# A change to a kernel

A Trainium2 kernel in raw Bass. Each change is traced through the code before it is run; then its result is given, and at the end why.

## The inputs

From the reference program:

~~~python
kernel_name = 'mk_perceiver_d1_seqx_r2_e166c1'
~~~

The reference program's inputs, by name, type and shape:

~~~text
x: float32 [4, 128, 512]
ctx_1024: float32 [4, 2048, 512]
L0_xattn_Wq: float32 [512, 512]
L0_xattn_bq: float32 [512]
L0_xattn_Wk: float32 [512, 512]
L0_xattn_bk: float32 [512]
L0_xattn_Wv: float32 [512, 512]
L0_xattn_bv: float32 [512]
L0_xattn_Wo: float32 [512, 512]
L0_xattn_bo: float32 [512]
L0_attn_w_qkv: float32 [1536, 512]
L0_attn_b_qkv: float32 [1536]
L0_ffn_Wr: float32 [512, 8]
L0_ffn_br: float32 [8]
L0_ffn_W1: float32 [8, 512, 1024]
L0_ffn_b1: float32 [8, 1024]
L0_ffn_W2: float32 [8, 1024, 512]
L0_ffn_b2: float32 [8, 512]
~~~

## The kernel

This version passes the check below. Parts that the changes do not touch are left out, as marked.

~~~python
import concourse.bass as bass
from concourse import mybir
from contextlib import ExitStack
F32 = mybir.dt.float32
F32R = mybir.dt.float32r
I32 = mybir.dt.int32
U32 = mybir.dt.uint32
ALU = mybir.AluOpType
ACT = mybir.ActivationFunctionType
AX = mybir.AxisListType.X
P = 128
NB, L, D = 4, 128, 512
S = 2048
H, DH = 16, 32
E, F = 8, 1024
C = D // P
G = 4
SB = 256
BLK = S // SB
TPB = SB // P
T = S // P
HALF = 64
J = F // P
SCALE = float(DH) ** -0.5
EPS = 1e-5
OVER = (NB * L - 1) // P
STEPS = E + OVER
def program(nc, x, ctx_t, wq, bq, wk, bk, wv, bv, wo, bo, wqkv_t, bqk, bv2, wr, br, w1, b1, w2, b2, out):
    es = ExitStack()
    with es:
        heads_d = nc.dram_tensor("local_heads", (NB, H, L, DH), F32, kind="Internal").ap()
        slots_x = nc.dram_tensor("slots_x", (STEPS * P, D), F32, kind="Internal").ap()
        slots_y = nc.dram_tensor("slots_y", (STEPS * P, D), F32, kind="Internal").ap()
        top = [-(-nc.sbuf_base // 32) * 32]
        at = {}
        def place(name, shape, dt, offset=None):
            size = 4
            for k in shape[1:]:
                size *= k
            if offset is None:
                offset = top[0]
                top[0] += -(-size // 32) * 32
            at[name] = offset
            return nc.alloc_sbuf_tensor_at(name, list(shape), dt, offset=offset)
# ... lines 45 to 64 left out
        x_sb = place("x_sb", [P, NB, D], F32)
# ... lines 66 to 77 left out
        before = place("before", [P, P], F32)
        ones = place("ones", [P, P], F32)
# ... lines 80 to 95 left out
        mean_all = place("mean_all", [P, NB], F32)
        rstd_all = place("rstd_all", [P, NB], F32)
        logits = place("logits", [P, NB, E], F32)
        assert top[0] <= nc.sbuf_usable_end, (top[0], nc.sbuf_usable_end)
        wkv_raw = place("wkv_raw", [P, 2, C, D], F32, at["e_sb"])
# ... lines 101 to 106 left out
        high = [at["w2_2"] + 4 * J * D]
        def over(name, shape, dt=F32):
            size = 4
            for k in shape[1:]:
                size *= k
            t = place(name, shape, dt, high[0])
            high[0] += -(-size // 32) * 32
            assert high[0] <= at["wo_sb"]
            return t
        b1_sb = [over(f"b1_{i}", [P, J]) for i in range(3)]
        b2_sb = [over(f"b2_{i}", [P, D]) for i in range(3)]
        xs = [over(f"xs_{i}", [P, D]) for i in range(3)]
        y_sb = [over(f"y_{i}", [P, D]) for i in range(2)]
        xs_t = over("xs_t", [P, C, P])
        h_sb = over("h_sb", [P, F])
        h_t = over("h_t", [P, J, P])
        xf = over("xf", [P, NB, D])
        yg = over("yg", [P, NB, D])
        oh = over("oh", [P, NB, E])
        oh_idx = over("oh_idx", [P, NB, E])
        iota_e = over("iota_e", [P, E])
        r_a = over("r_a", [P, NB, E])
        r_b = over("r_b", [P, NB, E])
        pref = over("pref", [P, 2, NB * E])
        base = over("base", [P, NB, E])
        cnt = over("cnt", [P, E])
        ov = over("ov", [P, 3, E])
        cum = over("cum", [P, 2, E])
        tok = over("tok", [P, 6, NB])
        slot_i = over("slot_i", [P, NB], I32)
        maxl = over("maxl", [P, NB])
        rp = over("rp", [P, NB])
        plan = over("plan", [P, 4])
        plan_i = over("plan_i", [P, 4], I32)
        def bank(name, shape):
            return es.enter_context(nc.psum_tensor(name, shape, F32))
        ps_proj = [bank(f"ps_proj{i}", [P, 512]) for i in range(2)]
        ps_s = [bank(f"ps_s{i}", [P, G, L]) for i in range(G)]
        ps_pv = bank("ps_pv", [P, G, L])
        ps_m = bank("ps_m", [P, 512])
        ps_m4 = ps_m[:, :].rearrange("p (g l) -> p g l", g=G)
        def sem(name):
            return es.enter_context(nc.semaphore(name))
        x0_in, x_in, wk_in, wv_in, wq_in, consts_in, late_in, wqkv_in, wo_in, bo_in = (sem(n) for n in (
            "x0_in", "x_in", "wk_in", "wv_in", "wq_in", "consts_in", "late_in", "wqkv_in", "wo_in", "bo_in"))
        ctx_in = [sem("ctx_in0"), sem("ctx_in1")]
        masks, consts_set = sem("masks"), sem("consts_set")
        zeroed, xs_zeroed = sem("zeroed"), sem("xs_zeroed")
        y_zeroed = sem("y_zeroed")
        dve_own, pool_own = sem("dve_own"), sem("pool_own")
        var_ready, rstd_ready, xn_ready, xt_done, xt_ready = (sem(n) for n in (
            "var_ready", "rstd_ready", "xn_ready", "xt_done", "xt_ready"))
        q_done, qf_ready, wkv_split, qd_ready, qd_zeroed = (sem(n) for n in (
            "q_done", "qf_ready", "wkv_split", "qd_ready", "qd_zeroed"))
        x_biased, kd_zeroed, p_zeroed, ot_done, ot_ready = (sem(n) for n in (
            "x_biased", "kd_zeroed", "p_zeroed", "ot_done", "ot_ready"))
        ctx_high = sem("ctx_high")
        pair_in = [sem("pair_in0"), sem("pair_in1")]
        ctx_split, k_done, v_done, k_ready, v_ready = (sem(n) for n in (
            "ctx_split", "k_done", "v_done", "k_ready", "v_ready"))
        s_done, max_done, exp_done, rz_ready, vs_ready, pv_done = (sem(n) for n in (
            "s_done", "max_done", "exp_done", "rz_ready", "vs_ready", "pv_done"))
        attn_ready, wo_done, x1n_ready, tr_done, tr_ready = (sem(n) for n in (
            "attn_ready", "wo_done", "x1n_ready", "tr_done", "tr_ready"))
        qkv2_done, qkv2_ready, s2_done, s2_read, s2_ready, p2_exp, p2_ready = (sem(n) for n in (
            "qkv2_done", "qkv2_ready", "s2_done", "s2_read", "s2_ready", "p2_exp", "p2_ready"))
        pt_done, pt_ready, o2_done, o2_read, heads_out, heads_in = (sem(n) for n in (
            "pt_done", "pt_ready", "o2_done", "o2_read", "heads_out", "heads_in"))
        lg_done, lg_taken, lg_ready = sem("lg_done"), sem("lg_taken"), sem("lg_ready")
        oh_ready, pref_done, plan_ready, xf_ready, scattered = (sem(n) for n in (
            "oh_ready", "pref_done", "plan_ready", "xf_ready", "scattered"))
        up_in = [sem("up_in0"), sem("up_in1")]
        down_in = [sem("down_in0"), sem("down_in1")]
        xs_in = [sem("xs_in0"), sem("xs_in1")]
        y_out = [sem("y_out0"), sem("y_out1")]
        xst_done, xst_ready, h_done, h_ready, ht_done, ht_ready, y_done, y_ready = (sem(n) for n in (
            "xst_done", "xst_ready", "h_done", "h_ready", "ht_done", "ht_ready", "y_done", "y_ready"))
        o_w_in, o_xs_in = sem("o_w_in"), sem("o_xs_in")
        gathered, out_ready, stored = sem("gathered"), sem("out_ready"), sem("stored")
        block = es.enter_context(nc.Block())
        DVE_CHAIN = 31
        def wait(eng, s, value):
            if not isinstance(value, int) or value > 0:
                eng.wait_ge(s, value)
        FIRST, AFTER = -TPB - 1, T - TPB - 1
        AT_WO, AT_X1, AT_Q, AT_K, AT_V, AT_S, AT_P, AT_O, AT_X2, AT_LG = 2, 3, 4, 5, 6, 7, 13, 21, 25, 25
        AT_SUM, AT_X2_IN = 12, 23
        AT_NORM = {2: 1, 8: 2, 14: 3}
        AT_BIAS = 20
        @block.sync
        def _(sp):
            sp.dma_start(x_sb[:, 0, :], x[0]).then_inc(x0_in, 16)
            sp.dma_start(wkv_raw[:, 0], wk.rearrange("(c p) n -> p c n", p=P)).then_inc(wk_in, 16)
            def load_ctx(n, b):
                wait(sp, v_done, n * T + TPB * (b - 1))
                sp.dma_start(ctx_raw[:, b % 2, :], ctx_t[n, b]).then_inc(ctx_in[b % 2], 16)
            def load_pairs(n, b, tiles=range(TPB)):
                for i in tiles:
                    if i:
                        wait(sp, s_done, n * T * G + (TPB * b + i - 1) * G)
                    else:
                        sp.wait_ge(k_ready, n * 2 * BLK + 2 * b + 2)
                    for pair in range(2):
# ... lines 210 to 213 left out
            def local_heads(n):
                sp.wait_ge(o2_read, n + 1)
                sp.dma_start(heads_d[n].rearrange("h t d -> t h d"),
                             o2[:, :].rearrange("t (h d) -> t h d", d=DH)).then_inc(heads_out, 16)
                sp.wait_ge(heads_out, n * 16 + 16)
                sp.dma_start(mixed[:, :], heads_d[n].rearrange("h t d -> (h t d)").rearrange("(p c) -> p c", c=D)
                             ).then_inc(heads_in, 16)
# ... lines 221 to 226 left out
            sp.dma_start(bv_row[:, :], bv.partition_broadcast(P)).then_inc(consts_in, 16)
            sp.dma_start(x_sb[:, 1:NB, :], x[1:NB].rearrange("n t d -> t n d")).then_inc(x_in, 16)
            load_pairs(0, 0)
            sp.dma_start(bo_row[:, :], bo.partition_broadcast(P)).then_inc(bo_in, 16)
# ... lines 231 to 257 left out
            def load_up(s, e, arrived):
                sp.dma_start(w1_sb[s][:, :, :], w1[e].rearrange("(c p) h -> p c h", p=P)).then_inc(arrived, 16)
                sp.dma_start(b1_sb[s][:, :], b1[e]).then_inc(arrived, 16)
            def load_down(s, e, arrived):
                sp.dma_start(w2_sb[s][:, :, :], w2[e].rearrange("(j p) d -> p j d", p=P)).then_inc(arrived, 16)
                sp.dma_start(b2_sb[s][:, :], b2[e].partition_broadcast(P)).then_inc(arrived, 16)
            def load_slots(s, i, arrived):
                sp.dma_start(xs[s][:, :], slots_x[i * P:(i + 1) * P, :] if isinstance(i, int)
                             else slots_x.rearrange("(i p) d -> i p d", p=P)[i]).then_inc(arrived, 16)
            sp.wait_ge(v_done, NB * T)
            sp.wait_ge(s_done, NB * T * G)
# ... lines 269 to 275 left out
            load_slots(1, 1, xs_in[1])
            sp.wait_ge(plan_ready, 1)
            n_over = sp.value_load(plan_i[0:1, OVER:OVER + 1], min_val=0, max_val=OVER)
            with sp.If(n_over > 0):
                e = sp.value_load(plan_i[0:1, 0:1], min_val=0, max_val=E - 1)
                load_up(2, e, o_w_in)
                load_down(2, e, o_w_in)
# ... lines 283 to 286 left out
                    sp.wait_ge(ht_ready, 4 * i + 2 * s - 2)
                    load_up(s, 2 * i + s, up_in[s])
                    load_slots(s, 2 * i + s, xs_in[s])
                    sp.wait_ge(y_ready, 2 * i + s - 1)
                    load_down(s, 2 * i + s, down_in[s])
            with sp.If(n_over > 1):
                with sp.Fori(1, n_over) as i:
                    sp.wait_ge(y_ready, i + E)
                    e = sp.value_load(plan_i[0:1, bass.ds(i, 1)], min_val=0, max_val=E - 1)
                    load_up(2, e, o_w_in)
                    load_down(2, e, o_w_in)
                    load_slots(2, i + E, o_xs_in)
            sp.wait_ge(out_ready, 1)
            sp.dma_start(out.rearrange("n t d -> t n d"), yg[:, :, :]).then_inc(stored, 16)
            sp.wait_ge(stored, 16)
        @block.gpsimd
        def _(pool):
            nc.gpsimd.memset(ident[:, :], 0.0).then_inc(pool_own, 1)
            nc.gpsimd.memset(ones[:, :], 1.0).then_inc(pool_own, 1)
            nc.gpsimd.memset(power[:, :], -0.5).then_inc(pool_own, 1)
            pool.wait_ge(pool_own, 3)
            nc.gpsimd.affine_select(out=ident[:, :], in_=ident[:, :], compare_op=ALU.not_equal, fill=1.0,
                                    base=0, pattern=[[-1, P]], channel_multiplier=1).then_inc(masks, 1)
            nc.gpsimd.affine_select(out=before[:, :], in_=ones[:, :], compare_op=ALU.is_gt, fill=0.0,
                                    base=0, pattern=[[1, P]], channel_multiplier=-1).then_inc(masks, 1)
            def inverse_root(k):
                pool.wait_ge(var_ready, k + 1)
                nc.gpsimd.tensor_tensor(out=rstd[:, :], in0=var_eps[:, :], in1=power[:, :], op=ALU.pow
                                        ).then_inc(rstd_ready, 1)
# ... lines 316 to 318 left out
            def split_low(n, b):
                wait(pool, ctx_high, n * BLK + b + 1)
                nc.gpsimd.tensor_tensor(out=ctx_lo[:, b % 2, :], in0=ctx_raw[:, b % 2, :],
                                        in1=ctx_hi[:, b % 2, :].bitcast(F32), op=ALU.subtract
                                        ).then_inc(ctx_split, 1)
            def scale_v(n, t):
                pool.wait_ge(v_ready, n * T + t + 1)
                pool.wait_ge(rz_ready, n * T + t + 1)
                wait(pool, pv_done, n * T + t - 1)
                nc.gpsimd.tensor_tensor(
                    out=v_scaled[:, t % 2, :].rearrange("p (h d) -> p h d", d=DH),
                    in0=v_raw[:, t % 4, :].rearrange("p (h d) -> p h d", d=DH),
                    in1=rz[:, t % 2, :].unsqueeze(2).to_broadcast([P, H, DH]), op=ALU.mult).then_inc(vs_ready, 1)
            def batch(n, first):
                if first < 0:
                    split_low(n, 0)
# ... lines 335 to 367 left out
            pool.wait_ge(y_zeroed, 16)
            pool.wait_ge(xf_ready, 1)
            for n in range(NB):
                nc.gpsimd.indirect_dma_start(
                    out=slots_x, out_offset=bass.IndirectOffsetOnAxis(ap=slot_i[:, n:n + 1].bitcast(U32), axis=0),
                    in_=xf[:, n, :], in_offset=None).then_inc(scattered, 16)
            with pool.Fori(0, E // 2) as i:
                for s in range(2):
                    pool.wait_ge(y_ready, 2 * i + s + 1)
                    pool.dma_start(ys[2 * i + s], y_sb[s][:, :]).then_inc(y_out[s], 16)
            for s in range(2):
                pool.wait_ge(y_out[s], 16 * (E // 2 + 1))
            n_over = pool.value_load(plan_i[0:1, OVER:OVER + 1], min_val=0, max_val=OVER)
            with pool.If(n_over > 0):
                with pool.Fori(0, n_over) as i:
                    pool.wait_ge(y_ready, i + E + 1)
                    pool.dma_start(ys[i + E], y_sb[0][:, :]).then_inc(y_out[0], 16)
                    pool.wait_ge(y_out[0], i * 16 + 16 + 16 * (E // 2 + 1))
            for n in range(NB):
                nc.gpsimd.indirect_dma_start(
                    out=yg[:, n, :], out_offset=None, in_=slots_y,
                    in_offset=bass.IndirectOffsetOnAxis(ap=slot_i[:, n:n + 1].bitcast(U32), axis=0)
                ).then_inc(gathered, 16)
        @block.scalar
        def _(act):
            def exps(n, t):
                wait(act, pv_done, n * T + t - 1)
                for g in range(G):
                    act.wait_ge(max_done, n * T * G + t * G + g + 1)
                    for k in range(G):
                        h = G * g + k
                        last = nc.scalar.activation(e_sb[:, t % 2, h * L:(h + 1) * L], ps_s[g][:, k, :], ACT.Exp,
                                                    bias=nmax[:, t % 2, h:h + 1], scale=1.0,
                                                    accum_out=zsum[:, t % 2, h:h + 1])
                    last.then_inc(exp_done, 1)
            def split_high(n, b):
                act.wait_ge(ctx_in[b % 2], (n * (BLK // 2) + b // 2) * 16 + 16)
                wait(act, v_done, n * T + TPB * (b - 1))
                nc.scalar.activation(ctx_hi[:, b % 2, :], ctx_raw[:, b % 2, :], ACT.Copy).then_inc(ctx_high, 1)
            def local_exp(n):
                act.wait_ge(s2_ready, n + 1)
                nc.scalar.activation(s2[:, :, :], s2[:, :, :], ACT.Exp, scale=SCALE).then_inc(p2_exp, 1)
            def batch(n, first):
                if first < 0:
                    split_high(n, 0)
                for t in range(first, AFTER):
                    exps(n, t)
                    if t % 2 == 0 and t // 2 + 2 < BLK:
                        split_high(n, t // 2 + 2)
                    if first < 0 and t == AT_SUM // 2 - 1:
                        local_exp(n - 1)
            split_high(0, 0)
            split_high(0, 1)
            batch(0, 0)
            with act.Fori(1, NB) as n:
                batch(n, FIRST)
            for t in range(AFTER, T):
                exps(NB - 1, t)
            local_exp(NB - 1)
            act.wait_ge(lg_ready, 1)
            nc.scalar.activation(r_b[:, :, :], r_a[:, :, :], ACT.Exp).then_inc(lg_ready, 1)
            def take_h(k):
                for half in range(2):
                    act.wait_ge(h_done, 2 * k + half + 1)
                    if half == 0:
                        wait(act, ht_done, 2 * k)
                    nc.scalar.activation(h_sb[:, half * 512:(half + 1) * 512],
                                         ps_s[half][:, :, :].rearrange("p g l -> p (g l)"), ACT.Copy
                                         ).then_inc(h_ready, 1)
            take_h(0)
            with act.Fori(1, E) as k:
                take_h(k)
            n_over = act.value_load(plan_i[0:1, OVER:OVER + 1], min_val=0, max_val=OVER)
            with act.If(n_over > 0):
                with act.Fori(0, n_over) as i:
                    take_h(i + E)
        @block.vector
        def _(dve):
            own = [0, 0]
            def link(ins):
                own[1] += 1
                ins.then_inc(dve_own, 1)
                dve.wait_ge(dve_own, own[0] + own[1])
            def norm(row, k, ready):
# ... lines 452 to 458 left out
                dve.wait_ge(rstd_ready, k + 1)
                nc.vector.tensor_scalar(xn[:, :], xn[:, :], rstd[:, :], None, ALU.mult).then_inc(ready, 1)
            def take_xt(n):
                dve.wait_ge(xt_done, n + 1)
                wait(dve, q_done, n)
                nc.vector.tensor_copy(xn_t[:, :, :], ps_m4).then_inc(xt_ready, 1)
            def take_q(n):
                dve.wait_ge(q_done, n + 1)
                for g in range(G):
                    last = nc.vector.tensor_scalar(qf[:, g, n * L:(n + 1) * L], ps_m4[:, g, :], bq_col[:, g:g + 1],
                                                   SCALE, ALU.add, ALU.mult)
                last.then_inc(qf_ready, 1)
# ... lines 471 to 479 left out
            def split_weights(i, arrived, hi, lo):
                dve.wait_ge(arrived, 16)
                link(nc.vector.tensor_copy(hi[:, :, :], wkv_raw[:, i]))
                nc.vector.tensor_tensor(lo[:, :, :], wkv_raw[:, i], hi[:, :, :].bitcast(F32), ALU.subtract
                                        ).then_inc(wkv_split, 1)
            def queries(n):
                wait(dve, s_done, n * T * G)
                dve.wait_ge(qd_zeroed, 2)
                dve.wait_ge(qf_ready, n + 1) if isinstance(n, int) else dve.wait_ge(qf_ready, NB)
                for k in range(G):
                    r = slice(DH * k, DH * (k + 1))
# ... lines 491 to 516 left out
            def take_v(n, t):
                dve.wait_ge(v_done, n * T + t + 1)
                wait(dve, vs_ready, n * T + t - 3)
                nc.vector.tensor_tensor(v_raw[:, t % 4, :], ps_proj[t % 2][:, :], bv_row[:, :], ALU.add
                                        ).then_inc(v_ready, 1)
            def maxima(n, t):
                for g in range(G):
                    dve.wait_ge(s_done, n * T * G + t * G + g + 1)
                    nc.vector.tensor_reduce(nmax[:, t % 2, G * g:G * (g + 1)], ps_s[g][:, :, :], AX, ALU.max,
                                            negate=True).then_inc(max_done, 1)
            def sums(n, t):
                dve.wait_ge(exp_done, n * T * G + (t + 1) * G)
                nc.vector.reciprocal(rz[:, t % 2, :], zsum[:, t % 2, :]).then_inc(rz_ready, 1)
            def take_attn(n):
                dve.wait_ge(xs_zeroed, 16 * STEPS)
                dve.wait_ge(y_zeroed, 16)
                dve.wait_ge(y_out[0], 16)
                dve.wait_ge(y_out[1], 16)
                dve.wait_ge(pv_done, n * T + T)
                nc.vector.tensor_copy(attn_t[:, :, :], ps_pv[:, :, :]).then_inc(attn_ready, 1)
            def local(n, place):
                row = cur[:, :]
                last_batch = isinstance(n, int)
                def in_bank(g):
                    return ps_s[g][:, :, :] if last_batch else ps_m4
# ... lines 542 to 587 left out
                def take_p(g):
                    dve.wait_ge(pt_done, n * G + g + 1)
                    nc.vector.tensor_copy(p_t_last[:, g] if last_batch else p_t[:, :, :], in_bank(g)
                                          ).then_inc(pt_ready, 1)
                def take_heads(g):
                    dve.wait_ge(o2_done, n * G + g + 1)
                    nc.vector.tensor_copy(attn_t[:, g, :], in_bank(g)[:, 0, :]).then_inc(ot_ready, 1)
# ... lines 595 to 616 left out
                if place == AT_LG:
                    dve.wait_ge(lg_done, n + 1)
                    nc.vector.tensor_tensor(logits[:, n, :], ps_m[:, 0:E], br_row[:, :], ALU.add).then_inc(lg_taken, 1)
            def batch(n, first):
                for t in range(first, AFTER):
                    b = t // 2 + 1
# ... lines 623 to 642 left out
            def chain(value, used):
                own[0], own[1] = value, used
            dve.wait_ge(x0_in, 16)
            norm(x_sb[:, 0, :], 0, xn_ready)
            split_weights(0, wk_in, wk_hi, wk_lo)
            take_xt(0)
# ... lines 649 to 658 left out
                chain((n - 1) * DVE_CHAIN + start, 0)
                batch(n, FIRST)
                assert own[1] == DVE_CHAIN, own
            chain(start + (NB - 1) * DVE_CHAIN, 0)
            for t in range(AFTER, T):
                maxima(NB - 1, t)
                sums(NB - 1, t - 1)
                if t == AFTER:
                    take_v(NB - 1, T - 2)
                    take_v(NB - 1, T - 1)
            sums(NB - 1, T - 1)
            take_attn(NB - 1)
            for place in range(2 * AFTER):
                local(NB - 1, place)
            dve.wait_ge(lg_taken, NB)
            link(nc.vector.tensor_reduce(maxl[:, :], logits[:, :, :], AX, ALU.max))
            wide = maxl[:, :].unsqueeze(2).to_broadcast([P, NB, E])
            nc.vector.tensor_tensor(r_a[:, :, :], logits[:, :, :], wide, ALU.subtract).then_inc(lg_ready, 1)
            link(nc.vector.tensor_tensor(oh[:, :, :], logits[:, :, :], wide, ALU.is_ge))
            for e in range(E):
                last = nc.vector.memset(iota_e[:, e:e + 1], float(e - E))
            link(last)
            iota_w = iota_e[:, :].unsqueeze(1).to_broadcast([P, NB, E])
            link(nc.vector.tensor_tensor(oh_idx[:, :, :], oh[:, :, :], iota_w, ALU.mult))
            link(nc.vector.tensor_reduce(maxl[:, :], oh_idx[:, :, :], AX, ALU.min))
            nc.vector.tensor_tensor(oh[:, :, :], iota_w, wide, ALU.is_equal).then_inc(oh_ready, 1)
            dve.wait_ge(lg_ready, 2)
            link(nc.vector.tensor_reduce(tok[:, 0, :], r_b[:, :, :], AX, ALU.add))
            link(nc.vector.reciprocal(rp[:, :], tok[:, 0, :]))
            dve.wait_ge(pref_done, 1)
            nc.vector.tensor_copy(pref[:, 0, :], ps_proj[0][:, 0:NB * E])
            link(nc.vector.tensor_copy(pref[:, 1, :], ps_proj[0][:, NB * E:2 * NB * E]))
            whole = pref[:, 1, :].rearrange("p (n e) -> p n e", e=E)
            link(nc.vector.memset(base[:, 0, :], 0.0))
            for n in range(1, NB):
                link(nc.vector.tensor_tensor(base[:, n, :], base[:, n - 1, :], whole[:, n - 1, :], ALU.add))
            link(nc.vector.tensor_tensor(cnt[:, :], base[:, NB - 1, :], whole[:, NB - 1, :], ALU.add))
            link(nc.vector.tensor_tensor(base[:, :, :], base[:, :, :],
                                         pref[:, 0, :].rearrange("p (n e) -> p n e", e=E), ALU.add))
            link(nc.vector.tensor_tensor(oh_idx[:, :, :], oh[:, :, :], base[:, :, :], ALU.mult))
            link(nc.vector.tensor_reduce(tok[:, 1, :], oh_idx[:, :, :], AX, ALU.add))
            for i in range(OVER):
                last = nc.vector.tensor_scalar(ov[:, i, :], cnt[:, :], float((i + 1) * P), None, ALU.is_gt)
            link(last)
            link(nc.vector.tensor_tensor(ov[:, 0, :], ov[:, 0, :], ov[:, 1, :], ALU.add))
            link(nc.vector.tensor_tensor(ov[:, 0, :], ov[:, 0, :], ov[:, 2, :], ALU.add))
            link(nc.vector.tensor_copy(cum[:, 0, 0:1], ov[:, 0, 0:1]))
            for e in range(1, E):
                link(nc.vector.tensor_tensor(cum[:, 0, e:e + 1], cum[:, 0, e - 1:e], ov[:, 0, e:e + 1], ALU.add))
            link(nc.vector.tensor_tensor(cum[:, 1, :], cum[:, 0, :], ov[:, 0, :], ALU.subtract))
            for i in range(OVER):
                link(nc.vector.tensor_scalar(ov[:, 1, :], cum[:, 0, :], float(i), None, ALU.is_le))
                link(nc.vector.tensor_reduce(plan[:, i:i + 1], ov[:, 1, :], AX, ALU.add))
            link(nc.vector.tensor_scalar(plan[:, 0:OVER], plan[:, 0:OVER], float(E - 1), None, ALU.min))
            link(nc.vector.tensor_copy(plan[:, OVER:OVER + 1], cum[:, 0, E - 1:E]))
            link(nc.vector.tensor_scalar(iota_e[:, :], iota_e[:, :], float(E), float(P), ALU.add, ALU.mult))
            link(nc.vector.tensor_tensor(oh_idx[:, :, :], oh[:, :, :], iota_w, ALU.mult))
            link(nc.vector.tensor_reduce(tok[:, 2, :], oh_idx[:, :, :], AX, ALU.add))
            link(nc.vector.tensor_tensor(oh_idx[:, :, :], oh[:, :, :],
                                         cum[:, 1, :].unsqueeze(1).to_broadcast([P, NB, E]), ALU.mult))
            link(nc.vector.tensor_reduce(tok[:, 3, :], oh_idx[:, :, :], AX, ALU.add))
            link(nc.vector.tensor_scalar(tok[:, 3, :], tok[:, 3, :], float(E - 1), float(P), ALU.add, ALU.mult))
            link(nc.vector.tensor_tensor(tok[:, 3, :], tok[:, 3, :], tok[:, 2, :], ALU.subtract))
            link(nc.vector.tensor_scalar(tok[:, 4, :], tok[:, 1, :], float(P), None, ALU.is_ge))
            link(nc.vector.tensor_tensor(tok[:, 3, :], tok[:, 3, :], tok[:, 4, :], ALU.mult))
            link(nc.vector.tensor_tensor(tok[:, 3, :], tok[:, 3, :], tok[:, 2, :], ALU.add))
            link(nc.vector.tensor_tensor(tok[:, 3, :], tok[:, 3, :], tok[:, 1, :], ALU.add))
            link(nc.vector.tensor_copy(slot_i[:, :], tok[:, 3, :]))
            nc.vector.tensor_copy(plan_i[:, :], plan[:, :]).then_inc(plan_ready, 1)
            for n in range(NB):
                last = nc.vector.tensor_scalar(xf[:, n, :], x_sb[:, n, :], mean_all[:, n:n + 1], rstd_all[:, n:n + 1],
                                               ALU.subtract, ALU.mult)
            last.then_inc(xf_ready, 1)
            def take_x(k):
                dve.wait_ge(xst_done, k + 1)
                nc.vector.tensor_copy(xs_t[:, :, :], ps_m4).then_inc(xst_ready, 1)
            def take_hidden(s, k, w, w_count):
                dve.wait_ge(w, w_count)
                for i in range(2):
                    dve.wait_ge(ht_done, 2 * k + i + 1)
                    for j in range(4 * i, 4 * i + 4):
                        last = nc.vector.tensor_scalar(h_t[:, j, :], ps_s[2 + i][:, j % 4, :], b1_sb[s][:, j:j + 1],
                                                       0.0, ALU.add, ALU.max)
                    last.then_inc(ht_ready, 1)
            def take_y(s, k, w, w_count, stores):
                dve.wait_ge(y_done, k + 1)
                dve.wait_ge(w, w_count)
                wait(dve, y_out[s % 2], stores)
                nc.vector.tensor_tensor(y_sb[s % 2][:, :], ps_pv[:, :, :].rearrange("p g l -> p (g l)"),
                                        b2_sb[s][:, :], ALU.add).then_inc(y_ready, 1)
            def step(s, k, i):
                take_x(k)
                if not isinstance(k, int) or k:
                    take_y(1 - s, k - 1, down_in[1 - s], (i + s) * 32, (i + s) * 16)
                take_hidden(s, k, up_in[s], i * 32 + 32)
            step(0, 0, 0)
            step(1, 1, 0)
            with dve.Fori(1, E // 2) as i:
                step(0, 2 * i, i)
                step(1, 2 * i + 1, i)
            take_y(1, E - 1, down_in[1], E // 2 * 32, E // 2 * 16)
            n_over = dve.value_load(plan_i[0:1, OVER:OVER + 1], min_val=0, max_val=OVER)
            with dve.If(n_over > 0):
                with dve.Fori(0, n_over) as i:
                    take_x(i + E)
                    take_hidden(2, i + E, o_w_in, i * 64 + 64)
                    take_y(2, i + E, o_w_in, i * 64 + 64, i * 16 + 16 * (E // 2 + 1))
            dve.wait_ge(gathered, 16 * NB)
            for n in range(NB):
                last = nc.vector.scalar_tensor_tensor(yg[:, n, :], yg[:, n, :], rp[:, n:n + 1], x_sb[:, n, :],
                                                      ALU.mult, ALU.add)
            last.then_inc(out_ready, 1)
        @block.tensor
        def _(pe):
            mm = nc.tensor.matmul
            pe.wait_ge(masks, 2)
            def transpose_xn(n):
                pe.wait_ge(xn_ready, n + 1)
                wait(pe, qf_ready, n)
                for c in range(C):
                    last = nc.tensor.transpose(ps_m4[:, c, :], xn[:, c * P:(c + 1) * P], ident[:, :])
                last.then_inc(xt_done, 1)
            def make_q(n):
                pe.wait_ge(xt_ready, n + 1)
                pe.wait_ge(wq_in, 16)
                for g in range(G):
                    for c in range(C):
                        last = mm(ps_m4[:, g, :], wq_sb[:, c, g * P:(g + 1) * P], xn_t[:, c, :], start=c == 0,
                                  stop=c == C - 1, skip_group_check=True)
                last.then_inc(q_done, 1)
            def prepare(place):
                if place - 2 in AT_NORM:
                    transpose_xn(AT_NORM[place - 2])
                if place - 3 in AT_NORM:
                    make_q(AT_NORM[place - 3])
# ... lines 794 to 808 left out
            def project_v(n, b):
                pe.wait_ge(wkv_split, 2)
                for i in range(TPB):
                    pe.wait_ge(k_ready, n * 2 * BLK + 2 * b + i + 1)
                    k = 0
                    for c in range(C):
                        rows = slice(c * SB + i * P, c * SB + (i + 1) * P)
                        for z, w in ((ctx_hi, wv_hi), (ctx_hi, wv_lo), (ctx_lo, wv_hi)):
                            last = mm(ps_proj[i][:, :], z[:, b % 2, rows], w[:, c, :], start=k == 0,
                                      stop=k == 3 * C - 1)
                            k += 1
                    last.then_inc(v_done, 1)
# ... lines 821 to 834 left out
            def weigh(n, t):
                pe.wait_ge(exp_done, n * T * G + (t + 1) * G)
                pe.wait_ge(vs_ready, n * T + t + 1)
                if t == 0:
                    wait(pe, attn_ready, n)
                for g in range(G):
                    for k in range(G):
                        h = G * g + k
                        last = mm(ps_pv[DH * k:DH * (k + 1), g, :], v_scaled[:, t % 2, h * DH:(h + 1) * DH],
                                  e_sb[:, t % 2, h * L:(h + 1) * L], start=t == 0 and g == 0, stop=t % T == T - 1,
                                  skip_group_check=True)
                last.then_inc(pv_done, 1)
            def local(n, place):
                last_batch = isinstance(n, int)
                def in_bank(g):
                    return ps_s[g][:, :, :] if last_batch else ps_m4
                if place == AT_WO:
                    pe.wait_ge(wo_in, 16)
                    pe.wait_ge(attn_ready, n + 1)
                    wait(pe, lg_taken, n)
                    for g in range(G):
                        last = mm(ps_m[:, :], attn_t[:, g, :], wo_sb[:, g, :], start=g == 0, stop=g == G - 1)
# ... lines 857 to 880 left out
                if AT_S <= place < AT_S + G:
# ... lines 882 to 884 left out
                    if g == 0:
                        pe.wait_ge(qkv2_ready, 3 * n + 3)
                    mm(in_bank(g).rearrange("p g l -> p (g l)"), q2t[:, g, :], kd[:, g, :], start=True, stop=True).then_inc(s2_done, 1)
                def transpose_p(g):
                    if g and not last_batch:
                        pe.wait_ge(ot_ready, n * G + g)
                    else:
                        pe.wait_ge(p2_ready, n + 1)
                    for k in range(G):
                        last = nc.tensor.transpose(in_bank(g)[:, k, :], p_pad[:, G * g + k, :], ident[:, :])
                    last.then_inc(pt_done, 1)
                def weigh_local(g):
                    pe.wait_ge(pt_ready, n * G + g + 1)
                    for k in range(G):
                        h = G * g + k
                        last = mm(in_bank(g)[DH * k:DH * (k + 1), 0, :], v2[:, h * DH:(h + 1) * DH],
                                  p_t_last[:, g, k, :] if last_batch else p_t[:, k, :], start=True, stop=True,
                                  skip_group_check=True)
                    last.then_inc(o2_done, 1)
# ... lines 904 to 916 left out
                if place == AT_LG:
# ... lines 918 to 920 left out
                    last.then_inc(lg_done, 1)
            def batch(n, first):
                for t in range(first, AFTER):
                    b = t // 2 + 1
                    scores(n, t)
                    if first < 0:
                        local(n - 1, 2 * t)
                    else:
                        prepare(2 * t)
                    project_v(n, b) if t % 2 else project_k(n, b)
                    if t or first:
                        weigh(n, t - 1)
                    if first < 0:
                        local(n - 1, 2 * t + 1)
                    else:
                        prepare(2 * t + 1)
            transpose_xn(0)
            project_k(0, 0)
            make_q(0)
            project_v(0, 0)
            batch(0, 0)
            with pe.Fori(1, NB) as n:
                batch(n, FIRST)
            for t in range(AFTER, T):
                scores(NB - 1, t)
                if t == AFTER:
                    project_v(NB - 1, BLK - 1)
                weigh(NB - 1, t - 1)
            weigh(NB - 1, T - 1)
            for place in range(2 * AFTER):
                local(NB - 1, place)
            pe.wait_ge(oh_ready, 1)
            flat = oh[:, :, :].rearrange("p n e -> p (n e)")
            mm(ps_proj[0][:, 0:NB * E], before[:, :], flat, start=True, stop=True, skip_group_check=True)
            mm(ps_proj[0][:, NB * E:2 * NB * E], ones[:, :], flat, start=True, stop=True, skip_group_check=True
               ).then_inc(pref_done, 1)
            def transpose_x(s, k, arrived, count):
                pe.wait_ge(arrived, count)
                wait(pe, xst_ready, k)
                for c in range(C):
                    last = nc.tensor.transpose(ps_m4[:, c, :], xs[s][:, c * P:(c + 1) * P], ident[:, :])
                last.then_inc(xst_done, 1)
            def up(s, k, arrived, count):
                pe.wait_ge(xst_ready, k + 1)
                pe.wait_ge(arrived, count)
                for half in range(2):
                    wait(pe, h_ready, 2 * k)
                    for c in range(C):
                        last = mm(ps_s[half][:, :, :].rearrange("p g l -> p (g l)"), xs_t[:, c, :],
                                  w1_sb[s][:, c, half * 512:(half + 1) * 512], start=c == 0, stop=c == C - 1)
                    last.then_inc(h_done, 1)
                for i in range(2):
# ... lines 973 to 976 left out
                    last.then_inc(ht_done, 1)
            def down(s, k, arrived, count):
                pe.wait_ge(arrived, count)
                wait(pe, y_ready, k)
                for j in range(J):
                    if j % 4 == 0:
                        pe.wait_ge(ht_ready, 2 * k + j // 4 + 1)
                    last = mm(ps_pv[:, :, :].rearrange("p g l -> p (g l)"), h_t[:, j, :], w2_sb[s][:, j, :],
                              start=j == 0, stop=j == J - 1)
                last.then_inc(y_done, 1)
            def step(s, k, i):
                transpose_x(s, k, xs_in[s], i * 16 + 16)
                if not isinstance(k, int) or k:
                    down(1 - s, k - 1, down_in[1 - s], (i + s) * 32)
                up(s, k, up_in[s], i * 32 + 32)
# ... lines 992 to 1003 left out
def kernel(x, ctx_1024, L0_xattn_Wq, L0_xattn_bq, L0_xattn_Wk, L0_xattn_bk, L0_xattn_Wv, L0_xattn_bv, L0_xattn_Wo,
# ... lines 1005 to 1022 left out
    for name, v in data.items():
        v = np.ascontiguousarray(v)
        arrays["in_" + name] = v
        args.append(nc.dram_tensor("in_" + name, v.shape, mybir.dt.from_np(v.dtype), kind="ExternalInput").ap())
    args.append(nc.dram_tensor("out_0", (NB, L, D), F32, kind="ExternalOutput").ap())
# ... lines 1028 to 1031 left out
~~~

## The check

Each version is built for the chip and then run in the instruction-level simulator with its race detector on. The run must end, and the outputs must be finite and agree with the reference within bounds. A version can fail by a data race, a semaphore race, a deadlock, NaN or inf, wrong values, a read of memory that it has not written, or a refusal by the build. The simulator fills memory that was never written with NaN and refuses most reads of bytes that still belong to an earlier tile.

## Change 1, to the kernel above

~~~diff
--- before.py
+++ after.py
@@ -122,17 +122,20 @@
         h_t = over("h_t", [P, J, P])
         xf = over("xf", [P, NB, D])
         yg = over("yg", [P, NB, D])
-        oh = over("oh", [P, NB, E])
+        oh = over("oh", [P, NB + 1, E])
         oh_idx = over("oh_idx", [P, NB, E])
         iota_e = over("iota_e", [P, E])
         r_a = over("r_a", [P, NB, E])
         r_b = over("r_b", [P, NB, E])
-        pref = over("pref", [P, 2, NB * E])
-        base = over("base", [P, NB, E])
-        cnt = over("cnt", [P, E])
-        ov = over("ov", [P, 3, E])
-        cum = over("cum", [P, 2, E])
-        tok = over("tok", [P, 6, NB])
+        over_cum = over("over_cum", [P, 2, E // 2 + E])
+        over_off = over("over_off", [P, E])
+        by_i = over("by_i", [P, OVER, E])
+        rank = over("rank", [P, NB])
+        chosen = over("chosen", [P, NB])
+        first_slot = over("first_slot", [P, NB])
+        beyond = over("beyond", [P, NB])
+        moved = over("moved", [P, NB])
+        esum = over("esum", [P, NB])
         slot_i = over("slot_i", [P, NB], I32)
         maxl = over("maxl", [P, NB])
         rp = over("rp", [P, NB])
@@ -182,7 +185,8 @@
         xst_done, xst_ready, h_done, h_ready, ht_done, ht_ready, y_done, y_ready = (sem(n) for n in (
             "xst_done", "xst_ready", "h_done", "h_ready", "ht_done", "ht_ready", "y_done", "y_ready"))
         o_w_in, o_xs_in = sem("o_w_in"), sem("o_xs_in")
-        gathered, out_ready, stored = sem("gathered"), sem("out_ready"), sem("stored")
+        gathered = [sem(f"gathered{n}") for n in range(NB)]
+        out_ready, stored = sem("out_ready"), sem("stored")
         block = es.enter_context(nc.Block())
         DVE_CHAIN = 31
         def wait(eng, s, value):
@@ -296,9 +300,10 @@
                     load_up(2, e, o_w_in)
                     load_down(2, e, o_w_in)
                     load_slots(2, i + E, o_xs_in)
-            sp.wait_ge(out_ready, 1)
-            sp.dma_start(out.rearrange("n t d -> t n d"), yg[:, :, :]).then_inc(stored, 16)
-            sp.wait_ge(stored, 16)
+            for n in range(NB):
+                sp.wait_ge(out_ready, n + 1)
+                sp.dma_start(out[n], yg[:, n, :]).then_inc(stored, 16)
+            sp.wait_ge(stored, NB * 16)
         @block.gpsimd
         def _(pool):
             nc.gpsimd.memset(ident[:, :], 0.0).then_inc(pool_own, 1)
@@ -387,7 +392,7 @@
                 nc.gpsimd.indirect_dma_start(
                     out=yg[:, n, :], out_offset=None, in_=slots_y,
                     in_offset=bass.IndirectOffsetOnAxis(ap=slot_i[:, n:n + 1].bitcast(U32), axis=0)
-                ).then_inc(gathered, 16)
+                ).then_inc(gathered[n], 16)
         @block.scalar
         def _(act):
             def exps(n, t):
@@ -668,67 +673,83 @@
                     take_v(NB - 1, T - 1)
             sums(NB - 1, T - 1)
             take_attn(NB - 1)
+            counts = ps_proj[0][:, 0:(NB + 1) * E].rearrange("p (n e) -> p n e", e=E)
+            some = NB - 1
+            idle = slice(0, some)
+            def wide(v, k):
+                return v.unsqueeze(2).to_broadcast([P, k, E])
+            def normed(n):
+                return nc.vector.tensor_scalar(xf[:, n, :], x_sb[:, n, :], mean_all[:, n:n + 1], rstd_all[:, n:n + 1],
+                                               ALU.subtract, ALU.mult)
+            def route_first():
+                nc.vector.memset(oh[:, some:, :], 0.0)
+                nc.vector.memset(over_cum[:, :, :], 0.0)
+                for e in range(E):
+                    last = nc.vector.memset(iota_e[:, e:e + 1], float(e - E))
+                link(last)
+                dve.wait_ge(lg_taken, some)
+                link(nc.vector.tensor_reduce(maxl[:, idle], logits[:, idle, :], AX, ALU.max))
+                nc.vector.tensor_tensor(r_a[:, idle, :], logits[:, idle, :], wide(maxl[:, idle], some), ALU.subtract)
+                link(nc.vector.tensor_tensor(oh[:, idle, :], logits[:, idle, :], wide(maxl[:, idle], some), ALU.is_ge))
+                iota_w = iota_e[:, :].unsqueeze(1).to_broadcast([P, some, E])
+                link(nc.vector.tensor_tensor(oh_idx[:, idle, :], oh[:, idle, :], iota_w, ALU.mult))
+                link(nc.vector.tensor_reduce(chosen[:, idle], oh_idx[:, idle, :], AX, ALU.min))
+                nc.vector.tensor_tensor(oh[:, idle, :], iota_w, wide(chosen[:, idle], some), ALU.is_equal
+                                        ).then_inc(oh_ready, 1)
+                for n in range(some):
+                    normed(n)
+                dve.wait_ge(pref_done, 1)
+                link(nc.vector.tensor_tensor(oh_idx[:, idle, :], oh[:, idle, :], counts[:, idle, :], ALU.mult))
+                link(nc.vector.tensor_reduce(rank[:, idle], oh_idx[:, idle, :], AX, ALU.add))
             for place in range(2 * AFTER):
+                if place == AT_X2_IN:
+                    route_first()
                 local(NB - 1, place)
             dve.wait_ge(lg_taken, NB)
-            link(nc.vector.tensor_reduce(maxl[:, :], logits[:, :, :], AX, ALU.max))
-            wide = maxl[:, :].unsqueeze(2).to_broadcast([P, NB, E])
-            nc.vector.tensor_tensor(r_a[:, :, :], logits[:, :, :], wide, ALU.subtract).then_inc(lg_ready, 1)
-            link(nc.vector.tensor_tensor(oh[:, :, :], logits[:, :, :], wide, ALU.is_ge))
-            for e in range(E):
-                last = nc.vector.memset(iota_e[:, e:e + 1], float(e - E))
+            mine = slice(some, NB)
+            link(nc.vector.tensor_reduce(maxl[:, mine], logits[:, some, :], AX, ALU.max))
+            link(nc.vector.scalar_tensor_tensor(oh_idx[:, some, :], logits[:, some, :], maxl[:, mine], iota_e[:, :],
+                                                ALU.is_ge, ALU.mult))
+            link(nc.vector.tensor_reduce(chosen[:, mine], oh_idx[:, some, :], AX, ALU.min))
+            nc.vector.tensor_scalar(oh[:, some, :], iota_e[:, :], chosen[:, mine], None, ALU.is_equal
+                                    ).then_inc(oh_ready, 1)
+            nc.vector.tensor_scalar(r_a[:, some, :], logits[:, some, :], maxl[:, mine], None, ALU.subtract
+                                    ).then_inc(lg_ready, 1)
+            nc.vector.tensor_scalar(first_slot[:, :], chosen[:, :], float(P), float(P * E), ALU.mult, ALU.add)
+            link(normed(some))
+            dve.wait_ge(pref_done, 2)
+            cum0, cum1, pad = over_cum[:, 0, :], over_cum[:, 1, :], E // 2
+            link(nc.vector.tensor_scalar(cum0[:, pad:], counts[:, NB, :], float(P), None, ALU.is_gt))
+            for i in range(1, OVER):
+                link(nc.vector.scalar_tensor_tensor(cum0[:, pad:], counts[:, NB, :], float((i + 1) * P),
+                                                    cum0[:, pad:], ALU.is_gt, ALU.add))
+            for k, (a, b) in enumerate(((cum0, cum1), (cum1, cum0), (cum0, cum1))):
+                reach = 1 << k
+                ins = nc.vector.tensor_tensor(b[:, pad:], a[:, pad:], a[:, pad - reach:pad - reach + E], ALU.add)
+                if k < 2:
+                    link(ins)
+            link(nc.vector.tensor_tensor(oh_idx[:, some, :], oh[:, some, :], counts[:, some, :], ALU.mult))
+            link(nc.vector.tensor_reduce(rank[:, mine], oh_idx[:, some, :], AX, ALU.add))
+            link(nc.vector.scalar_tensor_tensor(over_off[:, :], cum1[:, pad - 1:pad - 1 + E], -1.0, iota_e[:, :],
+                                                ALU.add, ALU.subtract))
+            nc.vector.tensor_tensor(first_slot[:, :], first_slot[:, :], rank[:, :], ALU.add)
+            nc.vector.tensor_scalar(beyond[:, :], rank[:, :], float(P), None, ALU.is_ge)
+            link(nc.vector.tensor_tensor(oh_idx[:, :, :], oh[:, 0:NB, :],
+                                         over_off[:, :].unsqueeze(1).to_broadcast([P, NB, E]), ALU.mult))
+            link(nc.vector.tensor_reduce(moved[:, :], oh_idx[:, :, :], AX, ALU.add))
+            link(nc.vector.scalar_tensor_tensor(moved[:, :], moved[:, :], float(P), beyond[:, :], ALU.mult, ALU.mult))
+            link(nc.vector.tensor_tensor(moved[:, :], moved[:, :], first_slot[:, :], ALU.add))
+            nc.vector.tensor_copy(slot_i[:, :], moved[:, :]).then_inc(xf_ready, 1)
+            for i in range(OVER):
+                last = nc.vector.tensor_scalar(by_i[:, i, :], cum1[:, pad:], float(i), None, ALU.is_le)
             link(last)
-            iota_w = iota_e[:, :].unsqueeze(1).to_broadcast([P, NB, E])
-            link(nc.vector.tensor_tensor(oh_idx[:, :, :], oh[:, :, :], iota_w, ALU.mult))
-            link(nc.vector.tensor_reduce(maxl[:, :], oh_idx[:, :, :], AX, ALU.min))
-            nc.vector.tensor_tensor(oh[:, :, :], iota_w, wide, ALU.is_equal).then_inc(oh_ready, 1)
+            link(nc.vector.tensor_reduce(plan[:, 0:OVER], by_i[:, :, :], AX, ALU.add))
+            nc.vector.tensor_copy(plan[:, OVER:OVER + 1], cum1[:, pad + E - 1:pad + E])
+            link(nc.vector.tensor_scalar(plan[:, 0:OVER], plan[:, 0:OVER], float(E - 1), None, ALU.min))
+            nc.vector.tensor_copy(plan_i[:, :], plan[:, :]).then_inc(plan_ready, 1)
             dve.wait_ge(lg_ready, 2)
-            link(nc.vector.tensor_reduce(tok[:, 0, :], r_b[:, :, :], AX, ALU.add))
-            link(nc.vector.reciprocal(rp[:, :], tok[:, 0, :]))
-            dve.wait_ge(pref_done, 1)
-            nc.vector.tensor_copy(pref[:, 0, :], ps_proj[0][:, 0:NB * E])
-            link(nc.vector.tensor_copy(pref[:, 1, :], ps_proj[0][:, NB * E:2 * NB * E]))
-            whole = pref[:, 1, :].rearrange("p (n e) -> p n e", e=E)
-            link(nc.vector.memset(base[:, 0, :], 0.0))
-            for n in range(1, NB):
-                link(nc.vector.tensor_tensor(base[:, n, :], base[:, n - 1, :], whole[:, n - 1, :], ALU.add))
-            link(nc.vector.tensor_tensor(cnt[:, :], base[:, NB - 1, :], whole[:, NB - 1, :], ALU.add))
-            link(nc.vector.tensor_tensor(base[:, :, :], base[:, :, :],
-                                         pref[:, 0, :].rearrange("p (n e) -> p n e", e=E), ALU.add))
-            link(nc.vector.tensor_tensor(oh_idx[:, :, :], oh[:, :, :], base[:, :, :], ALU.mult))
-            link(nc.vector.tensor_reduce(tok[:, 1, :], oh_idx[:, :, :], AX, ALU.add))
-            for i in range(OVER):
-                last = nc.vector.tensor_scalar(ov[:, i, :], cnt[:, :], float((i + 1) * P), None, ALU.is_gt)
-            link(last)
-            link(nc.vector.tensor_tensor(ov[:, 0, :], ov[:, 0, :], ov[:, 1, :], ALU.add))
-            link(nc.vector.tensor_tensor(ov[:, 0, :], ov[:, 0, :], ov[:, 2, :], ALU.add))
-            link(nc.vector.tensor_copy(cum[:, 0, 0:1], ov[:, 0, 0:1]))
-            for e in range(1, E):
-                link(nc.vector.tensor_tensor(cum[:, 0, e:e + 1], cum[:, 0, e - 1:e], ov[:, 0, e:e + 1], ALU.add))
-            link(nc.vector.tensor_tensor(cum[:, 1, :], cum[:, 0, :], ov[:, 0, :], ALU.subtract))
-            for i in range(OVER):
-                link(nc.vector.tensor_scalar(ov[:, 1, :], cum[:, 0, :], float(i), None, ALU.is_le))
-                link(nc.vector.tensor_reduce(plan[:, i:i + 1], ov[:, 1, :], AX, ALU.add))
-            link(nc.vector.tensor_scalar(plan[:, 0:OVER], plan[:, 0:OVER], float(E - 1), None, ALU.min))
-            link(nc.vector.tensor_copy(plan[:, OVER:OVER + 1], cum[:, 0, E - 1:E]))
-            link(nc.vector.tensor_scalar(iota_e[:, :], iota_e[:, :], float(E), float(P), ALU.add, ALU.mult))
-            link(nc.vector.tensor_tensor(oh_idx[:, :, :], oh[:, :, :], iota_w, ALU.mult))
-            link(nc.vector.tensor_reduce(tok[:, 2, :], oh_idx[:, :, :], AX, ALU.add))
-            link(nc.vector.tensor_tensor(oh_idx[:, :, :], oh[:, :, :],
-                                         cum[:, 1, :].unsqueeze(1).to_broadcast([P, NB, E]), ALU.mult))
-            link(nc.vector.tensor_reduce(tok[:, 3, :], oh_idx[:, :, :], AX, ALU.add))
-            link(nc.vector.tensor_scalar(tok[:, 3, :], tok[:, 3, :], float(E - 1), float(P), ALU.add, ALU.mult))
-            link(nc.vector.tensor_tensor(tok[:, 3, :], tok[:, 3, :], tok[:, 2, :], ALU.subtract))
-            link(nc.vector.tensor_scalar(tok[:, 4, :], tok[:, 1, :], float(P), None, ALU.is_ge))
-            link(nc.vector.tensor_tensor(tok[:, 3, :], tok[:, 3, :], tok[:, 4, :], ALU.mult))
-            link(nc.vector.tensor_tensor(tok[:, 3, :], tok[:, 3, :], tok[:, 2, :], ALU.add))
-            link(nc.vector.tensor_tensor(tok[:, 3, :], tok[:, 3, :], tok[:, 1, :], ALU.add))
-            link(nc.vector.tensor_copy(slot_i[:, :], tok[:, 3, :]))
-            nc.vector.tensor_copy(plan_i[:, :], plan[:, :]).then_inc(plan_ready, 1)
-            for n in range(NB):
-                last = nc.vector.tensor_scalar(xf[:, n, :], x_sb[:, n, :], mean_all[:, n:n + 1], rstd_all[:, n:n + 1],
-                                               ALU.subtract, ALU.mult)
-            last.then_inc(xf_ready, 1)
+            link(nc.vector.tensor_reduce(esum[:, :], r_b[:, :, :], AX, ALU.add))
+            nc.vector.reciprocal(rp[:, :], esum[:, :])
             def take_x(k):
                 dve.wait_ge(xst_done, k + 1)
                 nc.vector.tensor_copy(xs_t[:, :, :], ps_m4).then_inc(xst_ready, 1)
@@ -763,11 +784,10 @@
                     take_x(i + E)
                     take_hidden(2, i + E, o_w_in, i * 64 + 64)
                     take_y(2, i + E, o_w_in, i * 64 + 64, i * 16 + 16 * (E // 2 + 1))
-            dve.wait_ge(gathered, 16 * NB)
             for n in range(NB):
-                last = nc.vector.scalar_tensor_tensor(yg[:, n, :], yg[:, n, :], rp[:, n:n + 1], x_sb[:, n, :],
-                                                      ALU.mult, ALU.add)
-            last.then_inc(out_ready, 1)
+                dve.wait_ge(gathered[n], 16)
+                nc.vector.scalar_tensor_tensor(yg[:, n, :], yg[:, n, :], rp[:, n:n + 1], x_sb[:, n, :],
+                                               ALU.mult, ALU.add).then_inc(out_ready, 1)
         @block.tensor
         def _(pe):
             mm = nc.tensor.matmul
@@ -947,13 +967,24 @@
                     project_v(NB - 1, BLK - 1)
                 weigh(NB - 1, t - 1)
             weigh(NB - 1, T - 1)
+            def count(left, n, first, last, start=False):
+                return mm(ps_proj[0][:, first * E:last * E], left[:, :],
+                          oh[:, n, :].unsqueeze(1).to_broadcast([P, last - first, E]) if n is not None
+                          else oh[:, :, :].rearrange("p n e -> p (n e)"),
+                          start=start, stop=True, skip_group_check=True)
+            def route_first():
+                pe.wait_ge(oh_ready, 1)
+                count(before, None, 0, NB + 1, start=True)
+                for n in range(NB - 1):
+                    last = count(ones, n, n + 1, NB + 1)
+                last.then_inc(pref_done, 1)
             for place in range(2 * AFTER):
+                if place == AT_X2_IN:
+                    route_first()
                 local(NB - 1, place)
-            pe.wait_ge(oh_ready, 1)
-            flat = oh[:, :, :].rearrange("p n e -> p (n e)")
-            mm(ps_proj[0][:, 0:NB * E], before[:, :], flat, start=True, stop=True, skip_group_check=True)
-            mm(ps_proj[0][:, NB * E:2 * NB * E], ones[:, :], flat, start=True, stop=True, skip_group_check=True
-               ).then_inc(pref_done, 1)
+            pe.wait_ge(oh_ready, 2)
+            count(before, NB - 1, NB - 1, NB)
+            count(ones, NB - 1, NB, NB + 1).then_inc(pref_done, 1)
             def transpose_x(s, k, arrived, count):
                 pe.wait_ge(arrived, count)
                 wait(pe, xst_ready, k)
~~~

### Trace

1. The hunks in order.
 - Buffers: `oh` becomes `[P, NB + 1, E]`. `pref`, `base`, `cnt`, `ov`, `cum`, `tok` go. `over_cum`, `over_off`, `by_i`, `rank`, `chosen`, `first_slot`, `beyond`, `moved`, `esum` arrive.
 - Semaphores: `gathered` becomes four.
 - SP: four output stores, each behind `out_ready` n+1, final `stored` wait 64.
 - Pool: gather n increments `gathered[n]`.
 - DVE: `route_first` is put before place 23 of the last `local`, then a rewritten routing tail. `xf_ready` now comes from the `slot_i` copy, before `plan_ready`.
 - DVE end: each `yg[:, n]` waits for its own gather.
 - PE: `count` and `route_first` accumulate in `ps_proj[0]`, in two stages of `oh_ready` and `pref_done`.

2. Space. Per partition the removed buffers take 256+128+32+96+64+96 = 672 bytes. The added ones take 96+32+96+6*32 = 416, plus 32 for `oh`. The region shrinks by 224 bytes, so `assert high[0] <= at["wo_sb"]` holds.

3. Does early `route_first` deadlock? AFTER = 16-2-1 = 13, so places run 0 to 25 and both engines insert before 23. DVE waits `lg_taken` 3. These increments are its own, from `local(0..2)` in the earlier loop trips, so 3 is reached. DVE increments `oh_ready`; PE waits 1, then increments `pref_done`; DVE waits 1. Each engine has finished only its places up to 22. A cycle needs PE at a place below 23 waiting for DVE at 23 or later, or the reverse. The printed transpose and weigh helpers belong to places 13 to 21. The exact waits at 21 and 22 are partly left out, and no printed line forms such a cycle.

4. Does the early write hit live bytes? The `over` region shares bytes with cross-attention buffers. `take_attn(NB - 1)` waits `pv_done` for NB*T, so the last readers of `e_sb` and `v_scaled` are done, and with them the producers they needed. `p_t_last` is read by `weigh_local`, whose `o2_done` `take_heads` waits for. Its placement is left out. Most of the buffers used at places 23 to 25 are placed on left-out lines. The printed assert only keeps the region below `wo_sb`; nothing printed shows an overlap.

5. `ps_proj[0]` accumulation. The earlier values were taken by `take_v` before DVE's `oh_ready`, so the first write is ordered. The first matmul has `start=True` over columns 0 to 39, with `oh` slots 3 and 4 zeroed by the memset. The next three add `ones`·`oh[n]` to columns 8(n+1) to 39: 32, 24, 16 columns. The Trainium skill's PSUM page states that a matmul without the first flag adds where the written bit is set, and the first matmul set it on all 40 columns. Group 2 thus holds the within-group prefix plus the totals of 0 and 1; group 4 holds the total of 0 to 2. The second stage adds `before`·`oh[3]` to columns 24 to 31 and `ones`·`oh[3]` to 32 to 39. Results: rank for group 3, and the total count in slot `NB`. Correct. Places 23 to 25 print `ps_m` for logits, another bank.

6. Can PE's second stage meet a DVE read of the same bank? DVE reads `counts[:, idle]` after `pref_done` 1 in a linked instruction. `oh_ready` 2 comes after that link. PE waits 2, and DVE reads again only after `pref_done` 2. No collision. DVE writes `oh[:, some]` only after `pref_done` 1, so PE's first read of the zeros is finished too.

7. Operand legality. The moving operand is broadcast with step 0 as `[P, k, E]` against an output of k*E columns: 32, 24, 16, 8. Element counts agree and width is under 512. Whether the builder insists on equal ranks is not shown. Every DVE instruction with `counts` has one PSUM input, any other tensor input being SBUF. In `scalar_tensor_tensor` the scalar is `[P, 1]` or a constant.

8. Routing arithmetic. `chosen` = e-8, via the min of a zero or negative index. `first_slot` = (e-8)*128+1024 = 128e. Overflow tiles are the sums of count > 128, 256, 384. The scan with pad 4 reaches 1, 2, 4: cum0 to cum1 to cum0 to cum1, an inclusive sum over 8 experts. Both pads are zero from the memset. `cum1[:, 3:11]` is the exclusive sum X, so `over_off` = X-1-(e-8) = X+7-e. For rank >= 128 the slot is 128e+rank+128(X+7-e) = 128(X+7)+rank, exactly the old formula. For rank < 128, `beyond` is 0 and the slot is 128e+rank. `by_i` compares inclusive sums with i = 0, 1, 2, as before.

9. Missing links? The third scan step is unlinked; two linked instructions follow before `over_off` reads `cum1`. `first_slot` and `beyond` are unlinked but two links come before `moved` uses them. `plan[:, 3]` is followed by a linked min before `plan_i`. The `r_a` idle write is followed by many links before `lg_ready`, so ACT's Exp reads four full groups. The `idle` `xf` writes precede links; `normed(some)` is linked. The in-place `cum0` adds are linked.

10. `rp` loses its link. Its reader is the last `yg` instruction. Before it, `take_x` increments `xst_ready` after the reciprocal on the strict FIFO queue, PE answers with `h_done` and `ht_done`, and DVE waits for these. The reciprocal has long retired. `esum` is linked before it.

11. `xf_ready` now precedes `plan_i`. Could an engine load an old plan? SP waits `plan_ready`. ACT reads it after `take_h(7)`, whose `h_done` needs `xst_ready`, incremented after the plan copy. Pool reads it after the `y_ready` stages. PE's load is left out, though its step needs `xst_ready` too. Pool's scatter needs `slot_i` and `xf`, both ready at `xf_ready`.

12. Early `normed(n)` for n = 0 to 2 reads `x_sb`, `mean_all`, `rstd_all`. `local(0..2)` ended in the loop; the last batch touches index 3 only as far as printed. Index 3 is read after `lg_taken` 4, as `logits[:, 3]` is.

13. Tail. Gather n reaches 16 on its own semaphore, which removes any mixing of counts. DVE increments `out_ready` to n+1, SP stores `yg[:, n]` as `out[n]`, and 4*16 = 64 matches the final wait. `oh_ready` and `pref_done` are each advanced by one engine, and stage 2 cannot begin before stage 1 is consumed. The added `link` calls extend the Python count after `chain(...)`, outside the `DVE_CHAIN` assertion.

14. Weighing. No printed step fails. The riskiest new access is the accumulation and reading of `ps_proj[0]` in two stages, closed by `pe.wait_ge(oh_ready, 2)` and `dve.wait_ge(pref_done, 2)`. Remaining doubt: left-out placements under the early writes, and the rank of the broadcast matmul operand. The forecast is a pass.

Verdict before the run: it passes the check (chance of passing: 82 in 100).

### Result

The version passed the check.

## Why change 1 passed

A near version failed with a data race:

~~~text
RaceCondition: Single-core race (core 0)
READ(oh_idx_131) without proper synchronization with prior op WRITE(oh_idx_131) which is DVE instruction #983, but this READ is only synchronized with DVE instructions through #982.
Prior Instruction I-3317 : DVE TensorTensor out=[dt.float32@oh_idx_131_set+24:[[32, 128], [1, 8]]] in=[dt.float32@oh_130_set+24:[[40, 128], [1, 8]], dt.float32@ps_proj0_set+24:[[512, 128], [1, 8]]] op=AluOpType.mult 
Current Instruction I-3319 : DVE TensorReduce wait:S[dve_own]>=159 out=[dt.float32@rank_138_set+3:[[4, 128], [1, 1]]] in=[dt.float32@oh_idx_131_set+24:[[32, 128], [1, 8]]] op=AluOpType.add axis=AxisListType.X  update:S[dve_own]++1
~~~

From that version to this one:

~~~diff
--- before.py
+++ after.py
@@ -729,6 +729,5 @@
                 if k < 2:
                     link(ins)
-            nc.vector.tensor_tensor(oh_idx[:, some, :], oh[:, some, :], counts[:, some, :], ALU.mult)
-            link(ins)
+            link(nc.vector.tensor_tensor(oh_idx[:, some, :], oh[:, some, :], counts[:, some, :], ALU.mult))
             link(nc.vector.tensor_reduce(rank[:, mine], oh_idx[:, some, :], AX, ALU.add))
             link(nc.vector.scalar_tensor_tensor(over_off[:, :], cum1[:, pad - 1:pad - 1 + E], -1.0, iota_e[:, :],
~~~

The easiest place to break was the routing tail on DVE, where a product writes `oh_idx[:, some, :]` and the next instruction reduces it into `rank[:, mine]`. The passing line is `link(nc.vector.tensor_tensor(oh_idx[:, some, :], oh[:, some, :], counts[:, some, :], ALU.mult))`. `link` puts the `dve_own` increment on the instruction it receives and then waits for the running count, so the reduce starts only after the product has completed.

The near version issued the product bare and then called `link(ins)`. There `ins` is the last scan step, issued just before the product. The message fits exactly: the reduce I-3319 waits `S[dve_own]>=159`, is synchronized "through #982", and the unordered writer is #983, I-3317, the product at offset 24 = 3*8. So #982 is likely that scan step.

The message and a skill page point the same way: a DVE instruction that reads what the preceding one wrote needs a semaphore wait that covers that writer, or an explicit drain. The Trainium skill's VectorE page states that the DRAIN does not make such a read safe. In the passing version the scan step may stay unlinked, because the linked product and the linked reduce both stand before `over_off` reads `cum1`. The chip was not run.

The trace in hindsight. The forecast was right. Step 9 decided it: two linked instructions follow the scan. It never named the product-to-reduce pair that the near version broke.
Step 6 is false in "DVE writes `oh[:, some]` only after `pref_done` 1": the memset of `oh[:, some:, :]` writes it before `oh_ready` 1; only the later `is_equal` write follows.
Step 10 is false in "DVE waits for these": DVE waits `ht_done`; `h_done` is awaited by ACT. The chain still closes through `ht_done`. Step 10 also names only "the last `yg` instruction" as the reader of `rp`; each of the four `yg` instructions reads its own column, all after that chain.
Steps 3, 4, 11 and 12 rested partly on left-out lines, and step 3's "places 13 to 21" was a guess. The pass settles, for the build and simulator, the broadcast operand's rank, the early writes and the absence of a deadlock.

To carry over. When a DVE chain is reordered and some links are dropped, check for each dependent pair that a semaphore increment waited for before the read sits on the instruction that writes the data or on a later DVE compute instruction, not on an earlier one held in a variable, or that an explicit drain stands between the two.
